# A change to a kernel

A Trainium2 kernel in raw Bass. Each change is traced through the code before it is run; then its result is given, and at the end why.

## The inputs

From the reference program:

~~~python
kernel_name = 'mk_cond_seq_d4_seqx_r4_fd4b12'
~~~

The reference program's inputs, by name, type and shape:

~~~text
x: float32 [8, 512, 256]
cond_256: float32 [8, 64]
L0_cond_attn_gamma_w: float32 [256, 64]
L0_cond_attn_beta_w: float32 [256, 64]
L0_cond_W_q: float32 [256, 256]
L0_cond_W_k: float32 [256, 256]
L0_cond_W_v: float32 [256, 256]
L0_cond_W_o: float32 [256, 256]
L0_cond_attn_alpha_w: float32 [256, 64]
L0_cond_ffn_gamma_w: float32 [256, 64]
L0_cond_ffn_beta_w: float32 [256, 64]
L0_cond_gate_w: float32 [1024, 256]
L0_cond_hidden_w: float32 [1024, 256]
L0_cond_out_w: float32 [256, 1024]
L0_cond_out_b: float32 [256]
L0_cond_ffn_alpha_w: float32 [256, 64]
L1_cond_norm_w: float32 [256, 64]
L1_cond_up_w: float32 [2048, 256]
L1_cond_down_w: float32 [256, 1024]
L2_cond_Wd: float32 [128, 256]
L2_cond_bd: float32 [128]
L2_cond_Wu: float32 [256, 128]
L2_cond_bu: float32 [256]
L2_cond_Wdd: float32 [32768, 64]
L2_cond_bdd: float32 [32768]
L2_cond_Wdu: float32 [32768, 64]
L2_cond_bdu: float32 [32768]
L3_cond_weight: float32 [256]
L3_cond_bias: float32 [256]
L3_cond_lin_w: float32 [256, 64]
L3_cond_lin_b: float32 [256]
~~~

## The kernel

This version passes the check below. Parts that the changes do not touch are left out, as marked.

~~~python
from contextlib import ExitStack
import numpy as np
import concourse.bass as bass
from concourse import mybir
F32 = mybir.dt.float32
F32R = mybir.dt.float32r
BF16 = mybir.dt.bfloat16
ALU = mybir.AluOpType
ACT = mybir.ActivationFunctionType
AX = mybir.AxisListType
P = 128
B, T, D = 8, 512, 256
HEADS, HD = 16, 16
NC = 64
FF = 1024
BN = 128
TT = T // P
KC = D // P
FC = FF // P
G = 4
NG = HEADS // G
STACKED = ((0, 0, 1, 1, 0, 2), (0, 1, 0, 1, 2, 0))
STACK = len(STACKED[0]) * HD
LEAD = 8
SOFTMAX_SCALE = 0.25
RMS_EPS, LN_EPS = 1e-6, 1e-5
DELTA_SCALE = 0.1
ROUND = 1.5 * 2.0 ** 23
HYPER = 2 * BN * D // 2
SLICE = HYPER // B
HN = 256
AG, AB, FG, FB, L1S = range(5)
NV = 5
R_ALPHA_A, R_ALPHA_F, R_ALPHA_F_B, R_L3 = range(4)
NR = 4
END = object()
class Mark:
    def __init__(self, counter, section, at):
        self.counter, self.section, self.at = counter, section, at
class Counter:
    def __init__(self, prog, sem, step):
        self.prog, self.sem, self.step, self.n, self.pre = prog, sem, step, 0, 0
    def mark(self):
        self.n += self.step
        return Mark(self, self.prog.section, self.n)
class Slot:
    def __init__(self, prog, name):
        self.name, self.free = name, []
        prog.slots.append(self)
class Section:
    def __init__(self, trips):
        self.trips, self.items, self.start, self.total, self.left = trips, {}, {}, {}, {}
class Engine:
    def __init__(self, prog, name, sem):
        self.prog, self.name = prog, name
        self.counter = Counter(prog, sem, 1)
        self.carrier = prog.carrier if name in ("pool", "sp") else None
    def __call__(self, fn, after=(), mark=None, carried=False):
        item = [fn, list(after), None, carried]
        self.prog.section.items.setdefault(self.name, []).append(item)
        self.last = item
        if mark is not None:
            item[2] = mark
            return mark.mark()
        return None
    def mark(self):
        if self.last[2] is None:
            self.last[2] = self.counter
            return self.counter.mark()
        return Mark(self.last[2], self.prog.section, self.last[2].n)
    def wait(self, *marks):
        self.prog.section.items.setdefault(self.name, []).append([None, list(marks), None, True])
    def play(self, e):
        for c in [self.counter] + [c for c in self.prog.counters if c.step != 1 and self.name == "sp"]:
            if c.pre:
                e.sem_inc(c.sem, c.pre)
        for section in self.prog.sections:
            items = section.items.get(self.name, [])
            if section.trips:
                for c, n in section.start.items():
                    if n:
                        e.wait_ge(c.sem, c.pre + n)
                if items:
                    with e.Fori(0, section.trips) as i:
                        self.play_items(e, items, section, i)
            else:
                self.play_items(e, items, section, None)
    def play_items(self, e, items, section, i):
        seen = {}
        for fn, marks, raised, carried in items:
            need = {}
            for m, back in [(m, 0) for m in marks if isinstance(m, Mark)] + [
# ... lines 93 to 103 left out
            for c, at in need.items():
                if at <= seen.get(c, -(10 ** 9)):
                    continue
                seen[c] = at
                e.wait_ge(c.sem, i * section.total[c] + (c.pre + at) if section.trips else c.pre + at)
                if section.trips and (self.carrier is not None or carried):
                    e.sem_inc(self.prog.carrier, 1)
# ... lines 111 to 114 left out
class Program:
    def __init__(self, nc, ctx):
        self.nc, self.ctx = nc, ctx
        self.slots, self.counters = [], []
        self.carrier = ctx.enter_context(nc.semaphore("carrier"))
        self.sections = [Section(0)]
        self.section = self.sections[0]
    def sem(self, name):
        return self.ctx.enter_context(self.nc.semaphore(name))
    def engine(self, name):
        e = Engine(self, name, self.sem(f"done_{name}"))
        self.counters.append(e.counter)
        return e
    def dma_counter(self, name):
        c = Counter(self, self.sem(f"dma_{name}"), 16)
        self.counters.append(c)
        return c
    def slot(self, name):
        return Slot(self, name)
    def loop(self, trips):
        s = Section(trips)
        s.start = {c: c.n for c in self.counters}
        self.sections.append(s)
        self.section = s
        for slot in self.slots:
            slot.free = [slot.name]
    def end_loop(self):
        s = self.section
        for c in self.counters:
            s.total[c] = c.n - s.start[c]
            c.n = s.start[c] + s.trips * s.total[c]
            c.pre = max(c.pre, s.total[c])
        for slot in self.slots:
            s.left[slot.name] = [m for m in slot.free if isinstance(m, Mark)]
        self.sections.append(Section(0))
        self.section = self.sections[-1]
        for slot in self.slots:
            slot.free = s.left[slot.name]
def weave(*flows):
    live = [[f[0], f[1], f[2] if len(f) > 2 else 10 ** 6] for f in flows]
    while live:
        for f in list(live):
            for _ in range(f[1]):
                if next(f[0], END) is END:
                    f[2] = 0
                    break
            f[2] -= 1
            if f[2] <= 0:
                live.remove(f)
def take(flow, n):
    for _ in range(n):
        next(flow, None)
def run(flow):
    for _ in flow:
        pass
def cond_seq(nc, x, cond_t, vec_t, row_t, wqk_t, wv_t, wo_t, wg_t, wh_t, wout_t, out_b, wup_t, wdown_t,
             hyper, wd_t, bdd_t, wu_t, bdu_t, bd, bu, lin_b, ln_w, ln_b, out):
    with ExitStack() as ctx:
        prog = Program(nc, ctx)
        pe, act, dve, pool, sp = (prog.engine(n) for n in ("pe", "act", "dve", "pool", "sp"))
        def dram(name, shape, dt):
            return nc.dram_tensor(name, shape, dt, kind="Internal").ap()
        qk_dram = dram("qk_parts", (2, 3, D, T), BF16)
        rows_dram = dram("rows", (B, NR * D), F32)
        hyper_dram = dram("hyper_out", (2 * B, HYPER), F32)
        mid_dram = dram("mid", (B, P, TT, D), F32)
        def sb(name, shape, dt=F32, on=ctx):
            return on.enter_context(nc.sbuf_tensor(name, shape, dt))
        psum = ctx.enter_context(nc.psum_tensor("psum", [P, 8, 512], F32))
        bank = [prog.slot(f"bank{k}") for k in range(8)]
        def mm(out_, lhs, rhs, start, stop, after=(), **kw):
            pe(lambda e, i: e.matmul(out_, lhs, rhs, start=start, stop=stop, **kw), after)
        def transpose(out_, in_, ident_, after=()):
            pe(lambda e, i: e.transpose(out_, in_, ident_), after)
        def activation(out_, in_, func, after=(), **kw):
            act(lambda e, i: e.activation(out_, in_, func, **kw), after)
            return act.mark()
        def copy(eng, out_, in_, after=()):
            if eng is act:
                return activation(out_, in_, ACT.Copy, after)
            eng(lambda e, i: e.tensor_copy(out_, in_), after)
            return eng.mark()
        def tt(eng, out_, a, b, op, after=()):
            eng(lambda e, i: e.tensor_tensor(out_, a, b, op), after)
            return eng.mark()
        def ts(eng, out_, a, s1, s2, op0, op1, after=()):
            eng(lambda e, i: e.tensor_scalar(out_, a, s1, s2, op0, op1), after)
            return eng.mark()
        def dma(counter, dst, src, after=()):
            def start(e, i):
                return e.dma_start(dst(i) if callable(dst) else dst, src(i) if callable(src) else src)
            return sp(start, after, mark=counter)
        def f32(ap):
            return ap.bitcast(F32)
        def fp32_terms(high, low, w_high, w_low):
            return ((high, w_high), (high, w_low), (low, w_high))
# ... lines 211 to 213 left out
        mhalf = sb("mhalf", [P, TT])
# ... lines 215 to 237 left out
        QS = sb("QS", [P, HEADS, T], BF16, big)
        KS = sb("KS", [P, HEADS, T], BF16, big)
        Hh = sb("Hh", [P, KC, T], F32R, big)
        Hl = sb("Hl", [P, KC, T], F32R, big)
        H = sb("H", [P, KC * T], F32, big)
        XN = H[:, :].rearrange("p (t d) -> p t d", t=TT)
        XA = sb("XA", [P, TT, D], F32, big)
        X1 = sb("X1", [P, TT, D], F32, big)
        VA = sb("VA", [P, TT, HEADS, 2 * HD], F32, big)
        MR = sb("MR", [3 * G, T], BF16, big)
        NM = sb("NM", [P, NG, TT, G], F32, big)
# ... lines 249 to 254 left out
        HW = sb("HW", [P, G * HN], F32, big)
        HO = sb("HO", [P, HN], F32, big)
        def split_pair(name, chunks, n):
            high = sb(name + "_high", [P, chunks, n], F32R, big)
            with ExitStack() as s:
                whole = sb(name + "_whole", [P, chunks, n], F32, s)
            return high, sb(name + "_low", [P, chunks, n], F32R, big), whole
# ... lines 262 to 268 left out
        WDN = sb("WDN", [P, FC, D], BF16, big)
        base = nc.sbuf_base
        with ExitStack() as s:
            PR = sb("PR", [P, 2, G, T], F32, s)
        with ExitStack() as s:
            Gh = sb("Gh", [P, KC, T], F32R, s)
            Gl = sb("Gl", [P, KC, T], F32R, s)
            QT = sb("QT", [P, 2, 3, T], BF16, s)
            QR = sb("QR", [P, T], F32, s)
        with ExitStack() as s:
            ROWV = sb("ROWV", [P, 4 * D], F32, s)
        with ExitStack() as s:
            HV = sb("HV", [P, 2, FF], F32, s)
            Q16 = sb("Q16", [P, 2, FF], BF16, s)
            QT16 = sb("QT16", [P, 2, FC, P], BF16, s)
        sb("hold_first", [P, 2 * G * T], F32, big)
        with ExitStack() as s:
            OA = sb("OA", [P, 2, T], F32, s)
            ON = sb("ON", [P, TT, D], F32, s)
            OTh = sb("OTh", [P, KC, T], F32R, s)
            OTl = sb("OTl", [P, KC, T], F32R, s)
        with ExitStack() as s:
            TAB = sb("TAB", [P, (NV + 3) * D], F32, s)
            DW = sb("DW", [P, FC * D], F32, s)
        with ExitStack() as s:
            SG = sb("SG", [P, 2, T], F32, s)
            PP = sb("PP", [P, 2, T], F32, s)
# ... lines 296 to 298 left out
        slot = {n: prog.slot(n) for n in
                ("QS", "KS", "H0", "H1", "Hparts", "Gparts", "QR", "XA", "X1", "VA", "MR", "NMp", "ss0", "ss1", "rms0", "rms1", "rec", "vec", "bc",
                 "HW", "HO", "QT0", "QT1", "PR0", "PR1", "HV0", "HV1", "Q160", "Q161", "QT160", "QT161",
                 "OA0", "OA1", "ON", "OT", "SG0", "SG1", "PP0", "PP1", "PX0", "PX1", "quant0", "quant1",
                 "qk_dram0", "qk_dram1")}
# ... lines 304 to 313 left out
        slot["XA_ready"] = dma(c_x, XA[:, :, :], x[0].rearrange("(t p) d -> p t d", p=P))
        def load_weights(name, whole, src, queue=sp):
            src = src.rearrange("(c p) n -> p c n", p=P)
            return queue(lambda e, i: e.dma_start(whole, src), mark=c_w[name])
        arrived = {"qk": load_weights("qk", WQK[:, :, :], wqk_t), "v": load_weights("v", WV[:, :, :], wv_t)}
        for n, v in enumerate((lin_b, ln_w, ln_b, out_b)):
            rowv_in = dma(c_rowv, ROWV[0:B, n * D:(n + 1) * D], v.partition_broadcast(B))
        def split_weights(name, high, low, whole, there, eng=dve):
            h2, l2, w2 = (w[:, :, :].rearrange("p c n -> p (c n)") for w in (high, low, whole))
            m_high = copy(act, h2, w2, [there])
            return tt(eng, l2, w2, f32(h2), ALU.subtract, [m_high])
# ... lines 325 to 343 left out
        bank[0].free = [m_v]
        slot["HO"].free = [m_tab, hyper_ready]
        def norm(th, src, src_ready, gamma, beta, banks, to="H"):
# ... lines 347 to 397 left out
        def load_vec(index, after):
            dve(lambda e, i: e.tensor_copy(vec[:, :], vecs[:, :, bass.ds(index(i), 1)].rearrange("p v o -> p (v o)")),
                after)
            return dve.mark()
        def next_batch(i):
            return 0 if i is None else (i + 1) % B
        def load_next():
            slot["XA_ready"] = dma(c_x, XA[:, :, :], lambda i: x[bass.ds(next_batch(i), 1)].rearrange("o (t p) d -> p (o t) d", p=P)
                        if i is not None else x[0].rearrange("(t p) d -> p t d", p=P), slot["XA"].free)
        def norm_next():
            mv = load_vec(next_batch, slot["vec"].free)
            act.wait(mv)
            halves = [norm(th, XA, [[slot["XA_ready"]]] * TT, AG, AB, (2 * th, 2 * th + 1)) for th in range(2)]
            for turn in range(5):
                for n in halves:
                    next(n)
                if turn == 1:
                    slot["XA"].free = [dve.mark()]
                yield
            slot["H_next"] = slot["H_tile"][TT - 1]
            slot["vec"].free = slot["vec_read"]
# ... lines 419 to 477 left out
        RING = (4, 5, 6)
        ring_at = [0]
        def ring():
            k = RING[ring_at[0] % len(RING)]
            ring_at[0] += 1
            return k
        def maxima(h, t, k, tiles=2):
            free = [m for b in range(tiles) for m in bank[k + b].free]
            for b in range(tiles):
                mm(psum[:, k + b, :], QS[0:STACK, h, (t + b) * P:(t + b + 1) * P], KS[0:STACK, h, :], True, True,
                   ([f"stacks{h // 8}"] if started[0] else slot[f"stacks{h // 8}"]) + free)
            m = pe.mark()
            out_ = NM[:, h // G, t:t + tiles, h % G]
            dve(lambda e, i: e.tensor_reduce(out_, psum[:, k:k + tiles, :], AX.X, ALU.max, negate=True), [m])
            r = dve.mark()
            for b in range(tiles):
                bank[k + b].free = [r]
            slot["nm"] = r
        def maxima_parts(g):
            m = copy(dve, NMp[:, :, 0, :], NM[:, g, :, :], [slot["nm"]] + slot["NMp"].free)
            yield
            m = tt(dve, NMr[:, :, :], NM[:, g, :, :], NMp[:, :, 0, :], ALU.subtract, [m])
            yield
            m = copy(dve, NMp[:, :, 1, :], NMr[:, :, :], [m])
            yield
            slot["parts"] = tt(dve, NMp[:, :, 2, :], NMr[:, :, :], NMp[:, :, 1, :], ALU.subtract, [m])
            yield
# ... lines 505 to 535 left out
        def attention():
            started[0] = True
            slot["mrow"] = {g: [f"mrow{g}"] for g in range(LEAD // G)}
            def products(g, kc, pr, ready):
                for j in range(G):
                    mm(psum[32 * j:32 * j + 32, 7, :], VA[:, kc, G * g + j, :], PR[:, pr, j, :], kc == 0, kc == TT - 1,
                       ready + (bank[7].free if kc == 0 else []) + ["V_ready"], tile_position=(0, 32 * j))
                m = pe.mark()
                slot[f"PR{pr}"].free = [m]
                return m
            def group_out(g, m):
                b = g % 2
                m = copy(act if g < 2 else dve, OA[:, b, :], psum[:, 7, :], [m] + slot[f"OA{b}"].free)
                bank[7].free = [m]
                return m
# ... lines 551 to 565 left out
            def scores(h, kc, pr, j):
                k = ring()
                mm(psum[:, k, :], KS[0:STACK + 3, h, kc * P:(kc + 1) * P], QS[0:STACK + 3, h, :], True, True,
                   [f"stacks{h // 8}"] + slot["mrow"][h // G] + bank[k].free)
                m = pe.mark()
                m = activation(PR[:, pr, j, :], psum[:, k, :], ACT.Exp, [m] + slot[f"PR{pr}"].free, scale=SOFTMAX_SCALE)
                bank[k].free = [m]
                return m
# ... lines 574 to 606 left out
            yield
        def attn_out(tb, ob):
            for c in range(KC):
                for t in range(TT):
# ... lines 611 to 644 left out
        def swiglu():
# ... lines 646 to 659 left out
            for f in range(FC):
                b = f % 2
                gb, hb = 2 * b, 2 * b + 1
                cols = slice(f * P, (f + 1) * P)
                marks = []
                pair = (((WGh, WGl), gb), ((WHh, WHl), hb))
                for n in range(2 if f == 0 else 1):
                    tok = slice(n * T // 2, (n + 1) * T // 2) if f == 0 else slice(0, T)
                    high, low = ([m[n], m[1]][f > 0] for m in (slot["H_high"], slot["H_tile"][1:3]))
                    for (wh, wl), bk in pair:
                        for kc in range(KC):
                            for w in (wh, wl):
                                mm(psum[:, bk, tok], w[:, kc, cols], Gh[:, kc, tok], kc == 0 and w is wh, False,
                                   high + bank[bk].free)
                    if f:
                        yield
                    for (wh, wl), bk in pair:
                        for kc in range(KC):
                            mm(psum[:, bk, tok], wh[:, kc, cols], Gl[:, kc, tok], False, kc == KC - 1, low)
                        marks.append(pe.mark())
                    if f == 0 and n == 0:
# ... lines 681 to 683 left out
                bank[gb].free = [m]
                m = tt(dve, PP[:, b, :], SG[:, b, :], psum[:, hb, :], ALU.mult, [m, marks[1]] + slot[f"PP{b}"].free)
                bank[hb].free = [m]
                slot[f"SG{b}"].free = [m]
                mh = activation(PPh[:, b, :], PP[:, b, :], ACT.Copy, [m] + slot[f"PX{b}"].free)
                yield
                ml = tt(dve, PPl[:, b, :], PP[:, b, :], f32(PPh[:, b, :]), ALU.subtract, [mh])
                slot[f"PP{b}"].free = [ml]
                if pend is not None:
# ... lines 693 to 698 left out
            for th in range(2):
                m = slot["halves"][th]
                al = bc[:, R_ALPHA_F:R_ALPHA_F + 1, :].broadcast_to([P, 2, D])
                dst = PP[:, th, :].rearrange("p (t d) -> p t d", t=2)
                m2 = tt(dve, dst, psum[:, 4 + th, :].rearrange("p (t d) -> p t d", t=2), al, ALU.mult,
                        [m] + slot[f"PP{th}"].free)
                bank[4 + th].free = [m2]
                x1 = X1[:, 2 * th:2 * th + 2, :]
                m2 = tt(dve, x1, x1, dst, ALU.add, [m2] + slot["X1_ready"])
                slot[f"PP{th}"].free = [m2]
                slot["X1_tile"][2 * th] = slot["X1_tile"][2 * th + 1] = [m2]
                yield
            slot["bc"].free = [m2]
        def geglu():
            pend = None
            def down(t, b, ready_):
                tb = psum[:, 4, :].bitcast(BF16)
                for f in range(FC):
                    transpose(tb[:, f * P:(f + 1) * P], Q16[:, b, f * P:(f + 1) * P], ident16[:, :],
                              ready_ + bank[4].free)
                m = pe.mark()
                slot[f"Q16{b}"].free = [m]
                m = copy(act, QT16[:, b, :, :].rearrange("p f t -> p (f t)"), tb, [m] + slot[f"QT16{b}"].free)
                bank[4].free = [m]
                return m
            def finish(t, b, ready_):
                for f in range(FC):
                    mm(psum[:, 5, 0:D], QT16[:, b, f, :], WDN[:, f, :], f == 0, f == FC - 1, ready_ + bank[5].free)
                m = pe.mark()
                slot[f"QT16{b}"].free = [m]
                dve(lambda e, i: e.scalar_tensor_tensor(out=X1[:, t, :], in0=psum[:, 5, 0:D], scalar=quant[:, b, 2:3],
                                                        in1=X1[:, t, :], op0=ALU.mult, op1=ALU.add), [m])
                m = dve.mark()
                bank[5].free = [m]
                slot[f"quant{b}"].free = [m]
                return m
            pair = 0
            last = older = None
            for t in range(TT):
                b = t % 2
                for hf in range(2):
                    gb, vb = 2 * (pair % 2), 2 * (pair % 2) + 1
                    pair += 1
                    marks = []
                    tok = slice(t * P, (t + 1) * P)
                    both = [(bk, slice(off + hf * 512, off + hf * 512 + 512)) for bk, off in ((gb, FF), (vb, 0))]
                    for bk, cols in both:
                        for kc in range(KC):
                            for w in (WUPh, WUPl):
                                mm(psum[:, bk, :], Hh[:, kc, tok], w[:, kc, cols], kc == 0 and w is WUPh, False,
                                   slot["H_high"][t // 2] + bank[bk].free)
                    for bk, cols in both:
                        for kc in range(KC):
                            mm(psum[:, bk, :], Hl[:, kc, tok], WUPh[:, kc, cols], False, kc == KC - 1, slot["H_tile"][t])
                        marks.append(pe.mark())
                    hv = HV[:, b, hf * 512:(hf + 1) * 512]
                    m = activation(hv, psum[:, gb, :], ACT.Gelu, [marks[0]] + slot[f"HV{b}"].free)
                    bank[gb].free = [m]
                    m = tt(dve, hv, hv, psum[:, vb, :], ALU.mult, [m, marks[1]])
                    bank[vb].free = [m]
                    dve(lambda e, i, b=b, hf=hf, hv=hv: e.tensor_reduce(
                        quant[:, b, 4 + hf:5 + hf], hv, AX.X, ALU.max, apply_absolute_value=True),
                        [m] + slot[f"quant{b}"].free)
                    if t == TT - 1 and hf == 1:
                        activation(spare[:, :], zero[:, :], ACT.Exp)
                    if hf == 0 and older is not None:
                        finish(*older)
                    if hf == 1 and last is not None:
                        older = (*last[0:2], [down(*last)])
                    yield
                hv = HV[:, b, :]
                m = tt(dve, quant[:, b, 0:1], quant[:, b, 4:5], quant[:, b, 5:6], ALU.max, [dve.mark()])
                m = ts(dve, quant[:, b, 1:2], quant[:, b, 0:1], 1e-5, 1.0 / 127.0, ALU.max, ALU.mult, [m])
                ts(dve, quant[:, b, 2:3], quant[:, b, 1:2], down_mean[:, :], None, ALU.mult, ALU.bypass, [m])
                dve(lambda e, i, b=b: e.reciprocal(quant[:, b, 3:4], quant[:, b, 1:2]))
                m = dve.mark()
                m2 = []
                free = slot[f"Q16{b}"].free + slot["QT_out"]
                cut = FF // 2 if t == TT - 1 else FF
                if cut < FF:
                    md = ts(dve, hv[:, cut:], hv[:, cut:], quant[:, b, 3:4], ROUND, ALU.mult, ALU.add, [m])
                    m2 = [ts(dve, Q16[:, b, cut:], hv[:, cut:], ROUND, None, ALU.subtract, ALU.bypass,
                             [md] + free)]
                m = activation(hv[:, 0:cut], hv[:, 0:cut], ACT.Identity, [m], scale=quant[:, b, 3:4], bias=rounds[:, 0:1])
                m = activation(Q16[:, b, 0:cut], hv[:, 0:cut], ACT.Identity, [m] + free,
                               scale=1.0, bias=rounds[:, 1:2])
                slot[f"HV{b}"].free = [m] + m2
                last = (t, b, [m] + m2)
            slot["Hparts"].free = [marks[1]]
            finish(*older)
            yield
            m = down(*last)
            yield
            m = finish(last[0], last[1], [m])
            there = dma(c_mid, lambda i: mid_dram[bass.ds(i, 1)].rearrange("o p t d -> (o p) t d"), X1[:, :, :], [m])
            slot["X1"].free = [there]
            yield
        def hyper_load(q):
            slot["HW_ready"] = [dma(c_hw, HW[:, :], lambda i: hyper[:, bass.ds(i * SLICE + q * G * HN, G * HN)],
                                    slot["HW"].free)]
        def hyper_slice(banks):
            quarters = SLICE // (G * HN)
            for q in range(quarters):
                bk = banks[q]
                for j in range(G):
                    mm(psum[32 * j:32 * j + 32, bk, 0:HN], hyper_lhs[:, :], HW[:, j * HN:(j + 1) * HN], True, True,
                       slot["HW_ready"] + bank[bk].free, tile_position=(0, 32 * j))
                m = pe.mark()
                slot["HW"].free = [m]
                if q + 1 < quarters:
                    hyper_load(q + 1)
                m = copy(act, HO[:, :], psum[:, bk, 0:HN], [m] + slot["HO"].free)
                bank[bk].free = [m]
                for j in range(G):
                    dma(c_ho, lambda i, q=q, j=j: hyper_dram[:, bass.ds(i * SLICE + (q * G + j) * HN, HN)],
                        HO[32 * j:32 * j + 2 * B, :], [m])
                slot["HO"].free = [Mark(c_ho, prog.section, c_ho.n)]
                yield
        slot["H_tile"] = [[] for _ in range(TT)]
# ... lines 818 to 820 left out
        for name, whole, src in (("o", WO[:, :, :], wo_t), ("gate", WG[:, :, :], wg_t), ("hidden", WH[:, :, :], wh_t),
                                 ("out", WOUT[:, :, :], wout_t), ("up", WUP[:, :, :], wup_t),
                                 ("down", DW[:, :].rearrange("p (c n) -> p c n", c=FC), wdown_t)):
            arrived[name] = load_weights(name, whole, src, pool)
        pe.wait(split_weights("qk", WQKh, WQKl, WQK, arrived["qk"]))
        pe.wait(split_weights("v", WVh, WVl, WV, arrived["v"]))
        run(qk_next(0, (2, 3)))
        run(qk_next(1, (2, 3)))
        run(v_next((4, 5)))
        rowv = ROWV[0:B, :]
        rows = X1[0:B, :, :].rearrange("p t d -> p (t d)")
        copy(dve, rows[:, 0:2 * D], psum[0:B, 6, 0:2 * D], [m_tab, rowv_in])
        tt(dve, rows[:, 2 * D:3 * D], psum[0:B, 6, D:2 * D], rowv[:, 3 * D:4 * D], ALU.mult)
        m_rows = tt(dve, rows[:, 3 * D:4 * D], psum[0:B, 7, 0:D], rowv[:, 0:D], ALU.add)
        bank[6].free = bank[7].free = [m_rows]
# ... lines 836 to 840 left out
        slot["X1"].free = [rows_there]
        sp.wait(rows_there)
        lead = maxima_lead(tuple(range(8)))
        pe.wait(ones_there, va_init)
        act.wait(m_rows)
        for name, high, low, whole in (("o", WOh, WOl, WO), ("gate", WGh, WGl, WG), ("hidden", WHh, WHl, WH),
                                       ("out", WOUTh, WOUTl, WOUT), ("up", WUPh, WUPl, WUP)):
            pe.wait(split_weights(name, high, low, whole, arrived[name], dve if name == "o" else pool))
            take(lead, 4)
        dve(lambda e, i: e.tensor_reduce(quant[:, 0, 0:1], DW[:, :], AX.X, ALU.add, apply_absolute_value=True),
# ... lines 851 to 855 left out
        bank[3].free = [m]
# ... lines 857 to 860 left out
        signs_ready = ts(dve, WDN[:, :, :].rearrange("p c n -> p (c n)"), DW[:, :], -1.0, None, ALU.max, ALU.bypass, [m])
        pe.wait(signs_ready)
        run(lead)
        prog.loop(B)
# ... lines 865 to 887 left out
        run(qk0)
        mv = load_vec(lambda i: i, slot["vec"].free)
        act.wait(mv)
        na, nb = (norm(th, X1, slot["X1_tile"], FG, FB, (2 * th, 2 * th + 1), "G") for th in range(2))
        take(fin, 1)
# ... lines 893 to 905 left out
        run(nv)
        m = tt(pool, X1[:, :, :], X1[:, :, :], bc[:, R_ALPHA_F_B:R_ALPHA_F_B + 1, :].broadcast_to([P, TT, D]), ALU.add,
               slot["rms1"].free)
        slot["X1_ready"] = [m]
        take(ffn, 5)
        weave((ffn, 1, 4 * FC - 8), (lead, 1, 4 * FC - 8))
        activation(spare[:, :], zero[:, :], ACT.Gelu)
        na, nb = (norm(th, X1, slot["X1_tile"], L1S, None, (2 * th, 2 * th + 1)) for th in range(2))
# ... lines 914 to 928 left out
        run(qk1)
        weave((l1, 1, 7), (lead, 1, 7))
        take(l1, 1)
        take(hyp, 1)
        take(lead, 3)
        take(l1, 1)
        run(lead)
        run(l1)
        slot["vec"].free = slot["vec_read"]
        for name in ("stacks0", "stacks1", "V_ready"):
            prog.section.left[name] = slot[name]
        for g in range(LEAD // G):
            prog.section.left[f"mrow{g}"] = slot["mrow"][g]
        prog.end_loop()
        big.close()
        x3 = [sb(f"x3_{k}", [P, TT, D]) for k in range(2)]
        xth = [sb(f"xth{k}", [P, KC, T], F32R) for k in range(2)]
        xtl = [sb(f"xtl{k}", [P, KC, T], F32R) for k in range(2)]
        raw = [sb(f"raw{k}", [P, 2, D]) for k in range(2)]
        wb = [sb(f"wb{k}", [P, 2, D]) for k in range(2)]
        wbh = [sb(f"wbh{k}", [P, 2, D], F32R) for k in range(2)]
        wbl = [sb(f"wbl{k}", [P, 2, D], F32R) for k in range(2)]
        dn = [sb(f"dn{k}", [P, T]) for k in range(2)]
        dnh = [sb(f"dnh{k}", [P, T], F32R) for k in range(2)]
        dnl = [sb(f"dnl{k}", [P, T], F32R) for k in range(2)]
        y = [sb(f"y{k}", [P, TT, D]) for k in range(2)]
        l3row = [sb(f"l3row{k}", [P, D]) for k in range(2)]
        stats = [sb(f"stats{k}", [P, TT, 6]) for k in range(2)]
        mv2 = [sb(f"mv{k}", [P, TT, 2]) for k in range(2)]
        rstd = [sb(f"rstd{k}", [P, 2, TT]) for k in range(2)]
        wbase = sb("wbase", [P, 2, D])
        wbias = sb("wbias", [P, 2, D])
        bd_col = sb("bd_col", [P, 1])
        bu_bc = sb("bu_bc", [P, D])
        w2_bc = sb("w2_bc", [P, D])
        c_in2 = prog.dma_counter("in2")
        c_x3 = [prog.dma_counter(f"x3_{k}") for k in range(2)]
        c_y = [prog.dma_counter(f"y_{k}") for k in range(2)]
        names2 = [f"{n}{k}" for n in ("x3", "xt", "raw", "wb", "wbp", "dn", "dnp", "y", "l3", "st") for k in range(2)]
        s2 = {n: prog.slot("t_" + n) for n in names2}
        everything = [Mark(c, prog.sections[0], c.n) for c in prog.counters if c.n]
        for e in (pe, act, dve, pool, sp):
            e.wait(*everything)
        dma(c_in2, wbase[:, 0, :].rearrange("p (c n) -> p c n", c=KC), wd_t.rearrange("(c p) n -> p c n", p=P))
        dma(c_in2, wbase[:, 1, :], wu_t)
        dma(c_in2, wbias[:, 0, :].rearrange("p (c n) -> p c n", c=KC), bdd_t.rearrange("(c p) n -> p c n", p=P))
        dma(c_in2, wbias[:, 1, :], bdu_t)
        dma(c_in2, bd_col[:, :], bd.rearrange("(p o) -> p o", o=1))
        dma(c_in2, bu_bc[:, :], bu.partition_broadcast(P))
        m = dma(c_in2, w2_bc[:, :], ln_w.partition_broadcast(P))
        dve(lambda e, i: e.scalar_tensor_tensor(out=wbase[:, :, :], in0=wbias[:, :, :], scalar=DELTA_SCALE,
                                                in1=wbase[:, :, :], op0=ALU.mult, op1=ALU.add), [m])
        tt(dve, w2_bc[:, :], w2_bc[:, :], w2_bc[:, :], ALU.mult, [m])
        dve.mark()
        prog.loop(B // 2)
        def l2l3(k):
            def at(i):
                return 2 * i + k
            b0 = 4 * k
            xk = x3[k]
            n = c_x3[k]
            free = s2[f"x3{k}"].free + s2[f"raw{k}"].free + s2[f"l3{k}"].free
            dma(n, xk[:, :, :], lambda i: mid_dram[bass.ds(at(i), 1)].rearrange("o p t d -> (o p) t d"), free)
            for kc in range(KC):
                dma(n, raw[k][:, 0, kc * BN:(kc + 1) * BN],
                    lambda i, kc=kc: hyper_dram[bass.ds(at(i) + kc * B, 1), 0:HYPER // 2]
                    .rearrange("o (p n) -> (o p) n", p=P))
                dma(n, raw[k][64 * kc:64 * kc + 64, 1, :],
                    lambda i, kc=kc: hyper_dram[bass.ds(at(i) + kc * B, 1), HYPER // 2:HYPER]
                    .rearrange("o (p n) -> (o p) n", p=64))
            there = dma(n, l3row[k][:, :], lambda i: rows_dram[bass.ds(at(i), 1), 3 * D:4 * D].broadcast_to([P, D]))
            yield
            dve(lambda e, i: e.scalar_tensor_tensor(out=wb[k][:, :, :], in0=raw[k][:, :, :], scalar=DELTA_SCALE,
                                                    in1=wbase[:, :, :], op0=ALU.mult, op1=ALU.add),
                [there] + s2[f"wb{k}"].free)
            m = dve.mark()
            s2[f"raw{k}"].free = [m]
            mh = activation(wbh[k][:, :, :], wb[k][:, :, :], ACT.Copy, [m] + s2[f"wbp{k}"].free)
            w_ready = tt(dve, wbl[k][:, :, :], wb[k][:, :, :], f32(wbh[k][:, :, :]), ALU.subtract, [mh])
            s2[f"wb{k}"].free = [w_ready]
            for c in range(KC):
                bk = b0 + c
                for t in range(TT):
                    transpose(psum[:, bk, t * P:(t + 1) * P], xk[:, t, c * P:(c + 1) * P], ident[:, :],
                              [there] + bank[bk].free)
                m = pe.mark()
                mh = activation(xth[k][:, c, :], psum[:, bk, :], ACT.Copy, [m] + s2[f"xt{k}"].free)
                x_ready = tt(dve, xtl[k][:, c, :], psum[:, bk, :], f32(xth[k][:, c, :]), ALU.subtract, [mh])
                bank[bk].free = [x_ready]
            mp = tt(pool, xk[:, :, :], xk[:, :, :], bu_bc[:, :].unsqueeze(1).broadcast_to([P, TT, D]), ALU.add,
                    [m, there])
            yield
            bk = b0 + 2
            q = 0
            for kc in range(KC):
                cols = slice(kc * BN, (kc + 1) * BN)
                for w, h in ((wbh, xth), (wbh, xtl), (wbl, xth)):
                    mm(psum[:, bk, :], w[k][:, 0, cols], h[k][:, kc, :], q == 0, q == 5,
                       [w_ready, x_ready] + bank[bk].free)
                    q += 1
            m = pe.mark()
            s2[f"xt{k}"].free = [m]
            yield
            m = activation(dn[k][:, :], psum[:, bk, :], ACT.Relu, [m] + s2[f"dn{k}"].free, bias=bd_col[:, :])
            bank[bk].free = [m]
            mh = activation(dnh[k][:, :], dn[k][:, :], ACT.Copy, [m] + s2[f"dnp{k}"].free)
            ml = tt(dve, dnl[k][:, :], dn[k][:, :], f32(dnh[k][:, :]), ALU.subtract, [mh])
            s2[f"dn{k}"].free = [ml]
            for th in range(2):
                bk = b0 + th
                for t2 in range(2):
                    t = 2 * th + t2
                    q = 0
                    for h, w in ((dnh, wbh), (dnh, wbl), (dnl, wbh)):
                        mm(psum[:, bk, t2 * D:(t2 + 1) * D], h[k][:, t * P:(t + 1) * P], w[k][:, 1, :], q == 0, q == 2,
                           [ml] + bank[bk].free)
                        q += 1
                m = pe.mark()
                xt2 = xk[:, 2 * th:2 * th + 2, :]
                m2 = tt(dve, xt2, psum[:, bk, :].rearrange("p (t d) -> p t d", t=2), xt2, ALU.add, [m, mp])
                bank[bk].free = [m2]
            s2[f"dnp{k}"].free = [m]
            s2[f"wbp{k}"].free = [m]
            yield
            for t in range(TT):
                dve(lambda e, i, t=t: e.bn_stats(stats[k][:, t, :], xk[:, t, :]), [m2])
            m = dve.mark()
            for t in range(TT):
                dve(lambda e, i, t=t: e.bn_aggr(mv2[k][:, t, :], stats[k][:, t, :]), [m] + s2[f"st{k}"].free, carried=True)
            m_s = dve.mark()
            m = ts(pool, rstd[k][:, 0, :], mv2[k][:, :, 1], 1.0, LN_EPS, ALU.mult, ALU.add, [m_s] + s2[f"st{k}"].free)
            m = tt(pool, rstd[k][:, 1, :], rstd[k][:, 0, :], mhalf[:, :], ALU.pow, [m])
            for t in range(TT):
                ts(dve, y[k][:, t, :], xk[:, t, :], mv2[k][:, t, 0:1], rstd[k][:, 1, t:t + 1], ALU.subtract, ALU.mult,
                   [m] + s2[f"y{k}"].free)
            m = dve.mark()
            s2[f"x3{k}"].free = [m]
            s2[f"st{k}"].free = [m]
            yield
            m = tt(dve, y[k][:, :, :], y[k][:, :, :], w2_bc[:, :].unsqueeze(1).broadcast_to([P, TT, D]), ALU.mult, [m])
            m = tt(pool, y[k][:, :, :], y[k][:, :, :], l3row[k][:, :].unsqueeze(1).broadcast_to([P, TT, D]), ALU.add, [m])
            s2[f"l3{k}"].free = [m]
            m = dma(c_y[k], lambda i: out[bass.ds(at(i), 1)].rearrange("o (t p) d -> p (o t) d", p=P), y[k][:, :, :], [m])
            s2[f"y{k}"].free = [m]
            yield
        weave((l2l3(0), 1), (l2l3(1), 1))
        prog.end_loop()
        sp.wait(*[Mark(c, prog.sections[0], c.n) for c in c_y])
        block = ctx.enter_context(nc.Block())
        block.sync(sp.play)
        block.gpsimd(pool.play)
        block.scalar(act.play)
        block.vector(dve.play)
        block.tensor(pe.play)
def kernel(x, cond_256, L0_cond_attn_gamma_w, L0_cond_attn_beta_w, L0_cond_W_q, L0_cond_W_k, L0_cond_W_v, L0_cond_W_o,
           L0_cond_attn_alpha_w, L0_cond_ffn_gamma_w, L0_cond_ffn_beta_w, L0_cond_gate_w, L0_cond_hidden_w, L0_cond_out_w,
           L0_cond_out_b, L0_cond_ffn_alpha_w, L1_cond_norm_w, L1_cond_up_w, L1_cond_down_w, L2_cond_Wd, L2_cond_bd,
           L2_cond_Wu, L2_cond_bu, L2_cond_Wdd, L2_cond_bdd, L2_cond_Wdu, L2_cond_bdu, L3_cond_weight, L3_cond_bias,
           L3_cond_lin_w, L3_cond_lin_b):
    import concourse.bacc as bacc
    from concourse.bass_utils import run_bass_kernel_spmd
    def a(v):
        return np.asarray(v)
    def tr(*ws):
        return np.concatenate([a(w) for w in ws], axis=0).T
    wdd = a(L2_cond_Wdd).reshape(BN, D, NC).transpose(2, 1, 0).reshape(NC, 2, -1)
    wdu = a(L2_cond_Wdu).reshape(D, BN, NC).transpose(2, 1, 0).reshape(NC, 2, -1)
    hyper = np.concatenate([wdd, wdu], axis=2).transpose(1, 0, 2).reshape(2 * NC, -1)
    arrays = {
# ... lines 1098 to 1111 left out
        "wd_t": tr(L2_cond_Wd),
        "bdd_t": a(L2_cond_bdd).reshape(BN, D).T,
        "wu_t": tr(L2_cond_Wu),
        "bdu_t": a(L2_cond_bdu).reshape(D, BN).T,
        "bd": a(L2_cond_bd),
        "bu": a(L2_cond_bu),
# ... lines 1118 to 1123 left out
    for name, v in arrays.items():
        v = np.ascontiguousarray(v)
        ins["in_" + name] = v
        args.append(nc.dram_tensor("in_" + name, v.shape, mybir.dt.from_np(v.dtype), kind="ExternalInput").ap())
    out = nc.dram_tensor("out", (B, T, D), F32, kind="ExternalOutput").ap()
# ... lines 1129 to 1131 left out
~~~

## The check

Each version is built for the chip and then run in the instruction-level simulator with its race detector on. The run must end, and the outputs must be finite and agree with the reference within bounds. A version can fail by a data race, a semaphore race, a deadlock, NaN or inf, wrong values, a read of memory that it has not written, or a refusal by the build. The simulator fills memory that was never written with NaN and refuses most reads of bytes that still belong to an earlier tile.

## Change 1, to the kernel above

~~~diff
--- before.py
+++ after.py
@@ -773,7 +773,7 @@
                 dve(lambda e, i, b=b: e.reciprocal(quant[:, b, 3:4], quant[:, b, 1:2]))
                 m = dve.mark()
                 m2 = []
-                free = slot[f"Q16{b}"].free + slot["QT_out"]
+                free = slot[f"Q16{b}"].free + slot["QT_out"][0:1 + b]
                 cut = FF // 2 if t == TT - 1 else FF
                 if cut < FF:
                     md = ts(dve, hv[:, cut:], hv[:, cut:], quant[:, b, 3:4], ROUND, ALU.mult, ALU.add, [m])
@@ -941,34 +941,49 @@
             prog.section.left[f"mrow{g}"] = slot["mrow"][g]
         prog.end_loop()
         big.close()
-        x3 = [sb(f"x3_{k}", [P, TT, D]) for k in range(2)]
-        xth = [sb(f"xth{k}", [P, KC, T], F32R) for k in range(2)]
-        xtl = [sb(f"xtl{k}", [P, KC, T], F32R) for k in range(2)]
-        raw = [sb(f"raw{k}", [P, 2, D]) for k in range(2)]
-        wb = [sb(f"wb{k}", [P, 2, D]) for k in range(2)]
-        wbh = [sb(f"wbh{k}", [P, 2, D], F32R) for k in range(2)]
-        wbl = [sb(f"wbl{k}", [P, 2, D], F32R) for k in range(2)]
-        dn = [sb(f"dn{k}", [P, T]) for k in range(2)]
-        dnh = [sb(f"dnh{k}", [P, T], F32R) for k in range(2)]
-        dnl = [sb(f"dnl{k}", [P, T], F32R) for k in range(2)]
-        y = [sb(f"y{k}", [P, TT, D]) for k in range(2)]
-        l3row = [sb(f"l3row{k}", [P, D]) for k in range(2)]
-        stats = [sb(f"stats{k}", [P, TT, 6]) for k in range(2)]
-        mv2 = [sb(f"mv{k}", [P, TT, 2]) for k in range(2)]
-        rstd = [sb(f"rstd{k}", [P, 2, TT]) for k in range(2)]
+        def two(name, shape, dt=F32):
+            return [sb(f"{name}{k}", shape, dt) for k in range(2)]
+        x3 = two("x3_", [P, TT, D])
+        xr = two("xr", [P, TT, D])
+        xth, xtl = two("xth", [P, KC, T], F32R), two("xtl", [P, KC, T], F32R)
+        raw = two("raw", [P, 2, D])
+        wb = two("wb", [P, 2, D])
+        wbh, wbl = two("wbh", [P, 2, D], F32R), two("wbl", [P, 2, D], F32R)
+        dn = two("dn", [P, T])
+        dnh, dnl = two("dnh", [P, T], F32R), two("dnl", [P, T], F32R)
+        y = two("y", [P, TT, D])
+        l3row = two("l3row", [P, D])
+        stats = two("stats", [P, TT, 6])
+        mv2 = two("mv", [P, TT, 2])
+        rstd = two("rstd", [P, 2, TT])
         wbase = sb("wbase", [P, 2, D])
         wbias = sb("wbias", [P, 2, D])
         bd_col = sb("bd_col", [P, 1])
         bu_bc = sb("bu_bc", [P, D])
         w2_bc = sb("w2_bc", [P, D])
         c_in2 = prog.dma_counter("in2")
-        c_x3 = [prog.dma_counter(f"x3_{k}") for k in range(2)]
-        c_y = [prog.dma_counter(f"y_{k}") for k in range(2)]
-        names2 = [f"{n}{k}" for n in ("x3", "xt", "raw", "wb", "wbp", "dn", "dnp", "y", "l3", "st") for k in range(2)]
-        s2 = {n: prog.slot("t_" + n) for n in names2}
+        c_x3, c_raw, c_l3, c_y = ([prog.dma_counter(f"{n}_{k}") for k in range(2)] for n in ("x3", "raw", "l3", "y"))
+        s2 = {f"{n}{k}": prog.slot(f"t_{n}{k}")
+              for n in ("x3", "xr", "xt", "raw", "wb", "wbp", "dn", "dnp", "y", "l3", "st") for k in range(2)}
+        def load_batch(k, at):
+            there = {}
+            there["x3"] = dma(c_x3[k], x3[k][:, :, :],
+                              lambda i: mid_dram[bass.ds(at(i), 1)].rearrange("o p t d -> (o p) t d"), s2[f"x3{k}"].free)
+            for kc in range(KC):
+                dma(c_raw[k], raw[k][:, 0, kc * BN:(kc + 1) * BN],
+                    lambda i, kc=kc: hyper_dram[bass.ds(at(i) + kc * B, 1), 0:HYPER // 2]
+                    .rearrange("o (p n) -> (o p) n", p=P), s2[f"raw{k}"].free)
+                there["raw"] = dma(c_raw[k], raw[k][64 * kc:64 * kc + 64, 1, :],
+                                   lambda i, kc=kc: hyper_dram[bass.ds(at(i) + kc * B, 1), HYPER // 2:HYPER]
+                                   .rearrange("o (p n) -> (o p) n", p=64))
+            there["l3"] = dma(c_l3[k], l3row[k][:, :],
+                              lambda i: rows_dram[bass.ds(at(i), 1), 3 * D:4 * D].broadcast_to([P, D]), s2[f"l3{k}"].free)
+            slot[f"loaded{k}"] = there
         everything = [Mark(c, prog.sections[0], c.n) for c in prog.counters if c.n]
         for e in (pe, act, dve, pool, sp):
             e.wait(*everything)
+        for k in range(2):
+            load_batch(k, lambda i, k=k: k)
         dma(c_in2, wbase[:, 0, :].rearrange("p (c n) -> p c n", c=KC), wd_t.rearrange("(c p) n -> p c n", p=P))
         dma(c_in2, wbase[:, 1, :], wu_t)
         dma(c_in2, wbias[:, 0, :].rearrange("p (c n) -> p c n", c=KC), bdd_t.rearrange("(c p) n -> p c n", p=P))
@@ -981,61 +996,52 @@
         tt(dve, w2_bc[:, :], w2_bc[:, :], w2_bc[:, :], ALU.mult, [m])
         dve.mark()
         prog.loop(B // 2)
+        for k in range(2):
+            slot[f"loaded{k}"] = {n: f"{n}_loaded{k}" for n in ("x3", "raw", "l3")}
         def l2l3(k):
-            def at(i):
-                return 2 * i + k
             b0 = 4 * k
-            xk = x3[k]
-            n = c_x3[k]
-            free = s2[f"x3{k}"].free + s2[f"raw{k}"].free + s2[f"l3{k}"].free
-            dma(n, xk[:, :, :], lambda i: mid_dram[bass.ds(at(i), 1)].rearrange("o p t d -> (o p) t d"), free)
-            for kc in range(KC):
-                dma(n, raw[k][:, 0, kc * BN:(kc + 1) * BN],
-                    lambda i, kc=kc: hyper_dram[bass.ds(at(i) + kc * B, 1), 0:HYPER // 2]
-                    .rearrange("o (p n) -> (o p) n", p=P))
-                dma(n, raw[k][64 * kc:64 * kc + 64, 1, :],
-                    lambda i, kc=kc: hyper_dram[bass.ds(at(i) + kc * B, 1), HYPER // 2:HYPER]
-                    .rearrange("o (p n) -> (o p) n", p=64))
-            there = dma(n, l3row[k][:, :], lambda i: rows_dram[bass.ds(at(i), 1), 3 * D:4 * D].broadcast_to([P, D]))
-            yield
+            xk, xo = x3[k], xr[k]
+            loaded = slot[f"loaded{k}"]
             dve(lambda e, i: e.scalar_tensor_tensor(out=wb[k][:, :, :], in0=raw[k][:, :, :], scalar=DELTA_SCALE,
                                                     in1=wbase[:, :, :], op0=ALU.mult, op1=ALU.add),
-                [there] + s2[f"wb{k}"].free)
+                [loaded["raw"]] + s2[f"wb{k}"].free)
             m = dve.mark()
             s2[f"raw{k}"].free = [m]
             mh = activation(wbh[k][:, :, :], wb[k][:, :, :], ACT.Copy, [m] + s2[f"wbp{k}"].free)
-            w_ready = tt(dve, wbl[k][:, :, :], wb[k][:, :, :], f32(wbh[k][:, :, :]), ALU.subtract, [mh])
-            s2[f"wb{k}"].free = [w_ready]
+            mp = tt(pool, xo[:, :, :], xk[:, :, :], bu_bc[:, :].unsqueeze(1).broadcast_to([P, TT, D]), ALU.add,
+                    [loaded["x3"]] + s2[f"xr{k}"].free)
+            x_read = []
             for c in range(KC):
                 bk = b0 + c
                 for t in range(TT):
                     transpose(psum[:, bk, t * P:(t + 1) * P], xk[:, t, c * P:(c + 1) * P], ident[:, :],
-                              [there] + bank[bk].free)
+                              [loaded["x3"]] + bank[bk].free)
                 m = pe.mark()
-                mh = activation(xth[k][:, c, :], psum[:, bk, :], ACT.Copy, [m] + s2[f"xt{k}"].free)
-                x_ready = tt(dve, xtl[k][:, c, :], psum[:, bk, :], f32(xth[k][:, c, :]), ALU.subtract, [mh])
+                mx = activation(xth[k][:, c, :], psum[:, bk, :], ACT.Copy, [m] + s2[f"xt{k}"].free)
+                if c == 0:
+                    w_ready = tt(dve, wbl[k][:, :, :], wb[k][:, :, :], f32(wbh[k][:, :, :]), ALU.subtract, [mh])
+                    s2[f"wb{k}"].free = [w_ready]
+                x_ready = tt(dve, xtl[k][:, c, :], psum[:, bk, :], f32(xth[k][:, c, :]), ALU.subtract, [mx])
                 bank[bk].free = [x_ready]
-            mp = tt(pool, xk[:, :, :], xk[:, :, :], bu_bc[:, :].unsqueeze(1).broadcast_to([P, TT, D]), ALU.add,
-                    [m, there])
+            s2[f"x3{k}"].free = [m, mp]
             yield
             bk = b0 + 2
             q = 0
-            for kc in range(KC):
-                cols = slice(kc * BN, (kc + 1) * BN)
-                for w, h in ((wbh, xth), (wbh, xtl), (wbl, xth)):
-                    mm(psum[:, bk, :], w[k][:, 0, cols], h[k][:, kc, :], q == 0, q == 5,
+            for w, h in ((wbh, xth), (wbh, xtl), (wbl, xth)):
+                for kc in range(KC):
+                    mm(psum[:, bk, :], w[k][:, 0, kc * BN:(kc + 1) * BN], h[k][:, kc, :], q == 0, q == 5,
                        [w_ready, x_ready] + bank[bk].free)
                     q += 1
             m = pe.mark()
             s2[f"xt{k}"].free = [m]
-            yield
             m = activation(dn[k][:, :], psum[:, bk, :], ACT.Relu, [m] + s2[f"dn{k}"].free, bias=bd_col[:, :])
             bank[bk].free = [m]
             mh = activation(dnh[k][:, :], dn[k][:, :], ACT.Copy, [m] + s2[f"dnp{k}"].free)
             ml = tt(dve, dnl[k][:, :], dn[k][:, :], f32(dnh[k][:, :]), ALU.subtract, [mh])
             s2[f"dn{k}"].free = [ml]
+            yield
             for th in range(2):
-                bk = b0 + th
+                bk = b0 + (0, 3)[th]
                 for t2 in range(2):
                     t = 2 * th + t2
                     q = 0
@@ -1044,36 +1050,44 @@
                            [ml] + bank[bk].free)
                         q += 1
                 m = pe.mark()
-                xt2 = xk[:, 2 * th:2 * th + 2, :]
+                xt2 = xo[:, 2 * th:2 * th + 2, :]
                 m2 = tt(dve, xt2, psum[:, bk, :].rearrange("p (t d) -> p t d", t=2), xt2, ALU.add, [m, mp])
                 bank[bk].free = [m2]
+                for t in (2 * th, 2 * th + 1):
+                    dve(lambda e, i, t=t: e.bn_stats(stats[k][:, t, :], xo[:, t, :]), [m2])
             s2[f"dnp{k}"].free = [m]
             s2[f"wbp{k}"].free = [m]
-            yield
-            for t in range(TT):
-                dve(lambda e, i, t=t: e.bn_stats(stats[k][:, t, :], xk[:, t, :]), [m2])
             m = dve.mark()
             for t in range(TT):
                 dve(lambda e, i, t=t: e.bn_aggr(mv2[k][:, t, :], stats[k][:, t, :]), [m] + s2[f"st{k}"].free, carried=True)
             m_s = dve.mark()
             m = ts(pool, rstd[k][:, 0, :], mv2[k][:, :, 1], 1.0, LN_EPS, ALU.mult, ALU.add, [m_s] + s2[f"st{k}"].free)
-            m = tt(pool, rstd[k][:, 1, :], rstd[k][:, 0, :], mhalf[:, :], ALU.pow, [m])
+            m_r = tt(pool, rstd[k][:, 1, :], rstd[k][:, 0, :], mhalf[:, :], ALU.pow, [m])
+            yield
             for t in range(TT):
-                ts(dve, y[k][:, t, :], xk[:, t, :], mv2[k][:, t, 0:1], rstd[k][:, 1, t:t + 1], ALU.subtract, ALU.mult,
-                   [m] + s2[f"y{k}"].free)
+                ts(dve, y[k][:, t, :], xo[:, t, :], mv2[k][:, t, 0:1], rstd[k][:, 1, t:t + 1], ALU.subtract, ALU.mult,
+                   [m_r] + s2[f"y{k}"].free)
             m = dve.mark()
-            s2[f"x3{k}"].free = [m]
+            s2[f"xr{k}"].free = [m]
             s2[f"st{k}"].free = [m]
             yield
             m = tt(dve, y[k][:, :, :], y[k][:, :, :], w2_bc[:, :].unsqueeze(1).broadcast_to([P, TT, D]), ALU.mult, [m])
-            m = tt(pool, y[k][:, :, :], y[k][:, :, :], l3row[k][:, :].unsqueeze(1).broadcast_to([P, TT, D]), ALU.add, [m])
+            m = tt(pool, y[k][:, :, :], y[k][:, :, :], l3row[k][:, :].unsqueeze(1).broadcast_to([P, TT, D]), ALU.add,
+                   [m, loaded["l3"]])
             s2[f"l3{k}"].free = [m]
-            m = dma(c_y[k], lambda i: out[bass.ds(at(i), 1)].rearrange("o (t p) d -> p (o t) d", p=P), y[k][:, :, :], [m])
+            m = pool(lambda e, i: e.dma_start(out[bass.ds(2 * i + k, 1)].rearrange("o (t p) d -> p (o t) d", p=P),
+                                              y[k][:, :, :]), [m], mark=c_y[k])
             s2[f"y{k}"].free = [m]
-            yield
-        weave((l2l3(0), 1), (l2l3(1), 1))
+            load_batch(k, lambda i: (2 * i + k + 2) % B)
+            yield
+        first, second = l2l3(0), l2l3(1)
+        take(first, 2)
+        weave((first, 1), (second, 1))
+        for k in range(2):
+            for n, m in slot[f"loaded{k}"].items():
+                prog.section.left[f"{n}_loaded{k}"] = [m]
         prog.end_loop()
-        sp.wait(*[Mark(c, prog.sections[0], c.n) for c in c_y])
+        sp.wait(*[Mark(c, prog.sections[0], c.n) for c in c_y + c_x3 + c_raw + c_l3])
         block = ctx.enter_context(nc.Block())
         block.sync(sp.play)
         block.gpsimd(pool.play)
~~~

### Trace

1. The diff, hunk by hunk.
- `geglu`: the Q16 write waits on `slot["QT_out"][0:1 + b]` instead of the whole list. It touches Q16, and through aliasing QT.
- After `big.close()`: `two(...)`; new tiles `xr0`, `xr1`; separate counters c_x3, c_raw, c_l3, c_y; new slot `xr`; `load_batch`; preloads of batches 0 and 1.
- Second loop: loads move to the end of the trip; `loaded` strings; the `bu` add goes to `xr`; the wbl subtraction moves after the first ACT copy; product order changes; the second half goes to bank b0+3; bn_stats move up; output DMA goes to Pool; new weave, `left` entries and final wait.

2. Loads in the second loop. The preload makes c_x3 = 16, c_raw = 64 (four DMAs), c_l3 = 16. One trip adds the same amounts, so the mark stored in `left` is 32, 128, 32, and `total` is 16, 64, 16. Is the first trip's wait right? `c.pre` becomes `total`, which SP adds up front. A previous-trip reference in trip 0 should be pre + 32 - 16 = 32 for c_x3, exactly pre plus preload. The lookup itself lies in the omitted part of `play_items`. Independently, every engine enters the loop through `e.wait_ge(c.sem, c.pre + n)` with n = 16 or 64, so trip 0 is covered.

3. Indices. `(2 * i + k + 2) % B` gives 2 and 3 at i=0, 4 and 5 at i=1, 6 and 7 at i=2, and 0 and 1 at i=3. The last pair is unused but in bounds, and `sp.wait` on c_x3, c_raw and c_l3 covers it. With `kc * B` the row reaches at most 15 of 16 in hyper_dram.

4. Can a refill overwrite data still being read? `s2["x3"].free = [m, mp]` holds the last transpose and the Pool add, the only readers of x3 now. raw is freed by the DVE mark of wb; l3row by the final Pool add. Each refill carries its own list. The four c_raw increments are awaited as a full 64, as the Trainium skill's DMA page requires for a shared count. This closes.

5. xr. Pool writes it after `loaded["x3"]` and the previous `xr` free; DVE adds PSUM after `[m, mp]`; bn_stats waits `[m2]`; y reads follow `m_r`, which follows all of these through DVE and Pool. `xr.free` is the mark after the four y writes. The first writer precedes the first reader, under the same name.

6. Stats. The new bn_stats of trip i overwrite what bn_aggr read in trip i-1. Pool waited on that bn_aggr mark, and DVE waited on `m_r` before writing y, so the overwrite is ordered. All four bn_stats precede `m = dve.mark()`, awaited by bn_aggr.

7. PSUM. Chain 0 uses banks 0, 1, 2, then 0 and 3; chain 1 uses 4, 5, 6, then 4 and 7. Bank 3 waits on `bank[3].free`, whose previous-trip mark is m2. Each t2 half closes its accumulation group before the next start in the same bank, and no later matmul adds to the first. The six products still have q running from 0 to 5, with one start and one stop.

8. wbl moves after the first `mx`. Its old readers on PE are covered by `wbp` through the ACT copy `mh`. PE's matmuls wait `[w_ready, x_ready]`, with `w_ready` defined at c == 0. This is ordered.

9. Output DMA on Pool. It waits for the Pool add's mark and raises c_y by 16; y is rewritten only after `s2["y"].free`. SBUF source and DRAM destination with equal dtype are legal for a Pool DMA. Every mark waited on is created earlier in generation, or in an earlier trip, so `take(first, 2)` and `weave` form no cycle. xr adds 8192 B in a phase of about 78 KiB plus the retained tiles, after the larger phase closed.

10. Back to `geglu`: which bytes does the shortened wait guard? All the alias stacks begin at `base`.
- HV: 2·1024·4 = 8192 B, 0..8192. Q16: 4096 B, so Q16[0] is 8192..10240 and Q16[1] is 10240..12288. QT16: 2·8·128·2 = 4096 B, so QT16[0] is 12288..14336 and QT16[1] is 14336..16384.
- Gh 0..4096, Gl 4096..8192, QT 2·3·512·2 = 6144 B: QT[0] is 8192..11264, QT[1] is 11264..14336. QR is 14336..16384.

11. If `QT_out` holds one completion for QT[0] then one for QT[1] (the assignment is omitted), is the slice sound for Q16? Q16[0] meets only QT[0] and waits for entry 0. Q16[1] meets both and waits for two entries. For Q16 itself this closes.

12. Does the removed wait guard anything else? QT16[0] lies wholly over the second and third parts of QT[1]. Its writer is `copy(act, QT16[:, b, ...], tb, [m] + slot[f"QT16{b}"].free)`. Before the change, Q16[0] waited for both QT transfers, so the transposes, and then this copy, inherited the wait.
- t=0, b=0: Q16[0] is now written after entry 0 alone; `last = (0, 0, ...)`.
- t=1, hf=1: `down(*last)` transposes Q16[0], then ACT writes QT16[0].
- End of t=1: only here does Q16[1] wait for entry 1, behind the QT16[0] copy in ACT's order.

13. Can another wait order QT[1]'s DMA before that copy? `slot["QT160"].free` is, in its printed uses, the previous trip's `finish` on PE, before this trip's QT. `run(qk1)` immediately precedes the weave with l1. The interleaved `lead` waits on `stacks0` for its eight heads, while qk1 evidently supplies the other heads: lead already runs before qk1. No printed wait supplies the order. The omitted lines of qk_next could, or `QT_out` could be a single mark, in which case the slice changes nothing. Under the two-mark form implied by the slice, the DMA's read of QT[1] and ACT's write of QT16[0] are unordered.

14. Weighing. The second loop closes everywhere traced; its riskiest access, the early refill of x3, is closed by `[m, mp]`. The remaining fault is the lost transitive wait: ACT overwrites 12288..14336 while the DMA out of QT[1] may still read it. A data race is expected, with doubt resting on the omitted assignment of `QT_out`.

Verdict before the run: it fails with a data race (chance of passing: 42 in 100).

### Result

The version failed with a data race.

~~~text
RaceCondition: Single-core race (core 0)
WRITE(QT16) without proper synchronization with prior op READ(QT) that updates dma_qk_out1 to 96, but this WRITE only waited on dma_qk_out1 >= 80. The prior op is SDMA packets on HWDGE queue of SP (qSPDynamicHW) engines 0,1,2,3,4,5,6,7,8,9,10,11,12,13,14,15 (#95 on engine 0).
Prior Instruction I-371 :  SP DMACopy out=[dt.bfloat16@qk_parts_set+458752:[[512, 128], [131072, 3], [1, 512]]] in=[dt.bfloat16@QT_set+1536:[[3072, 128], [512, 3], [1, 512]]] queue=qSPDynamicHW mode=Copy oob_is_err=True cce_op=AluOpType.bypass single_packet=False ant_dge_precooked=True  update:S[dma_qk_out1]+=16
Current Instruction I-1473 : ACT Activation wait:S[done_pe]>=R[Activation_tmp_1470] out=[dt.bfloat16@QT16_set:[[2048, 128], [1, 1024]]] in=[dt.bfloat16@psum_set+4096:[[8192, 128], [1, 1024]], 0, 1, 0] func=ActivationFunctionType.Copy  update:S[done_act]++1
~~~

## Trying a fix

Step 12 found this fault: READ(QT) is I-371's output transfer from QT[1], raising dma_qk_out1 to 96; WRITE(QT16) is I-1473, the `down` copy, covered only to 80. That copy needs the full `QT_out` wait; placing it there keeps the earlier Q16[0] write.

~~~diff
--- before.py
+++ after.py
@@ -719,5 +719,6 @@
                 m = pe.mark()
                 slot[f"Q16{b}"].free = [m]
-                m = copy(act, QT16[:, b, :, :].rearrange("p f t -> p (f t)"), tb, [m] + slot[f"QT16{b}"].free)
+                m = copy(act, QT16[:, b, :, :].rearrange("p f t -> p (f t)"), tb,
+                         [m] + slot[f"QT16{b}"].free + slot["QT_out"])
                 bank[4].free = [m]
                 return m
~~~

ACT now waits for both QT transfers before it writes QT16[0], so bytes 12288 to 14336 are free, while Q16[0] still waits for its own entry only. The transfers depend on no later GEGLU work, so a cycle is unlikely, and no tile grows. The remaining risk is a second fault in the rebuilt second loop, which the first message could have hidden; its waits close in the trace, so a pass is likely. Chance of passing: 82 in 100.

The patched version stopped with an error in the simulator.

~~~text
RuntimeError: Attempt to update semaphore #135 dma_y_0 in software dma but it must start at 0 and instead its value is 16
~~~

### A second try, on top of the first

The QT16 race no longer shows; another fault that it hid now stops the run. dma_y_0 stands at 16 when a software DMA first updates it. `end_loop` sets `c.pre = max(c.pre, s.total[c])`, which is 16 for `c_y`, and `play` makes SP add it before any section. Change 1 issues the output through `pool(...)`, a software DMA, whose semaphore must start at 0; dma_y_1 has the same fault. The Pool weight loads lie before the first loop, so their `pre` stays 0. A repair needs a zero start or a hardware queue. Returning only this transfer to SP through `dma` keeps the loop's padding arithmetic intact; removing the padding would alter `Program` and leave a register wait for 0 in trip 0.

~~~diff
--- before.py
+++ after.py
@@ -1077,6 +1077,6 @@
                    [m, loaded["l3"]])
             s2[f"l3{k}"].free = [m]
-            m = pool(lambda e, i: e.dma_start(out[bass.ds(2 * i + k, 1)].rearrange("o (t p) d -> p (o t) d", p=P),
-                                              y[k][:, :, :]), [m], mark=c_y[k])
+            m = dma(c_y[k], lambda i: out[bass.ds(2 * i + k, 1)].rearrange("o (t p) d -> p (o t) d", p=P),
+                    y[k][:, :, :], [m])
             s2[f"y{k}"].free = [m]
             load_batch(k, lambda i: (2 * i + k + 2) % B)
~~~

SP's hardware queue issued this output before the change with the same starting count of 16, so the refused update should vanish for both chains. SP now waits for the final Pool add before each refill, but every mark it awaits is generated earlier, so no cycle arises. Totals stay 16 per trip. The remaining risk is a race in the reordered second loop that this early stop could still hide; the traced waits weigh against it. Chance of passing: 85 in 100.

The patched version passed the check.

The pass confirms both repairs together; the patched version was not run on a chip. The added wait orders the transfer before the copy, and the simulator accepts on SP's hardware queue a counter that starts at 16, so the check no longer meets either fault. The last patch does not change that starting count: `c_y` still holds 16 before its first transfer, as it did before the change. Pool's issue of the output is given up, and SP's refills now queue behind the final Pool add. The first forecast's "its waits close in the trace" missed that start. The remark about a "register wait for 0" rests on left-out lines.

## Why change 1 failed

By the Trainium skill's DMA page, only the full semaphore count shows that a transfer is done; issue order and engine order do not. Before the change ACT wrote `Q16[0]` behind the whole `slot["QT_out"]`, so its later copies in `down` came after both transfers without listing them. A chip could be harmed too, with overwritten bytes sent to `qk_parts`; not run.

The second fault has its own rule, from the same page: a DMA's semaphore must be 0 at its first DMA use. The page states this for a DMA of either kind; the simulator enforces it here for software DMA, the kind that Pool issues, so the pass on SP shows only that the simulator allows the nonzero start there. SP's padding belongs to the program's way of writing a wait on the previous trip, and it comes before the output's first transfer. The output was safe from the refusal before the change because `dma` issued it from SP, whose hardware queue the simulator lets start at a nonzero count.

The trace in hindsight. Step 12 found the race. Step 9 missed the second fault: it judged the Pool DMA by its memories and dtypes, while step 2 had already noted that SP adds `c.pre` up front. Step 14 therefore closed the second loop too soon. Step 9's "about 78 KiB" is 78,148 bytes by the printed shapes, about 76.3 KiB, which changes nothing. Step 10's "All the alias stacks begin at `base`" is too wide: the stacks opened after `hold_first` start 16384 bytes later, though those it measures do begin at `base`. Step 11 assumed two entries in `QT_out`, whose assignment is left out; the race supports more than one, since otherwise the slice would have changed nothing. Step 13 guessed at omitted lines ("qk1 evidently supplies the other heads"); the race shows that no wait there covered ACT. The pass of the patched version supports the second loop's ordering, with the output on SP.

To carry over. When a wait on an aliased buffer's transfers is narrowed to the bytes of one writer, check every later writer on that engine, or fed by it, that had relied on the wider wait for other bytes of the alias. When a DMA moves to another engine's queue, check also what its semaphore holds before the first transfer.
